# A change to a kernel

A Trainium2 kernel in raw Bass. Each change is traced through the code before it is run; then its result is given, and at the end why.

## The inputs

The reference program's inputs, by name, type and shape:

~~~text
x: float32 [32, 112, 256]
ctx_1024: float32 [32, 375, 256]
mask_BxS2_bk1: bool [32, 375]
L0_attn_q_a: float32 [16, 256, 64]
L0_attn_q_b: float32 [16, 64, 16]
L0_attn_k_a: float32 [16, 256, 64]
L0_attn_k_b: float32 [16, 64, 16]
L0_attn_v_w: float32 [256, 256]
L0_attn_v_b: float32 [256]
L0_attn_o_w: float32 [256, 256]
L0_attn_o_b: float32 [256]
L0_xattn_Wq: float32 [256, 512]
L0_xattn_Wkv: float32 [256, 1024]
L0_xattn_Wo: float32 [512, 256]
L0_xattn_ln_x_g: float32 [256]
L0_xattn_ln_x_b: float32 [256]
L0_xattn_ln_l_g: float32 [256]
L0_xattn_ln_l_b: float32 [256]
L0_xattn_ln_o_g: float32 [256]
L0_xattn_ln_o_b: float32 [256]
L0_ffn_router_w: float32 [256, 8]
L0_ffn_router_b: float32 [8]
L0_ffn_W1: float32 [8, 256, 128]
L0_ffn_b1: float32 [8, 128]
L0_ffn_W2: float32 [8, 128, 256]
L0_ffn_b2: float32 [8, 256]
L1_attn_W_DQ: float32 [256, 64]
L1_attn_W_UQ: float32 [64, 256]
L1_attn_W_QR: float32 [64, 128]
L1_attn_W_DKV: float32 [256, 64]
L1_attn_W_UK: float32 [64, 256]
L1_attn_W_UV: float32 [64, 256]
L1_attn_W_KR: float32 [256, 8]
L1_attn_W_O: float32 [256, 256]
L1_xattn_Wq: float32 [256, 256]
L1_xattn_Wk: float32 [256, 256]
L1_xattn_Wv: float32 [256, 256]
L1_xattn_Wo: float32 [256, 256]
L1_xattn_bo: float32 [256]
L1_ffn_wq: float32 [256, 256]
L1_ffn_wk: float32 [256, 256]
L1_ffn_wv: float32 [256, 256]
L1_ffn_wp: float32 [256, 256]
L1_ffn_wo: float32 [256, 256]
L1_ffn_ln1_g: float32 [256]
L1_ffn_ln1_b: float32 [256]
L1_ffn_ln2_g: float32 [256]
L1_ffn_ln2_b: float32 [256]
L1_ffn_sel_w: float32 [256, 32]
L1_ffn_keys: float32 [32, 256, 128]
L1_ffn_values: float32 [32, 128, 256]
~~~

## The kernel

This version passes the check below. Parts that the changes do not touch are left out, as marked.

~~~python
from contextlib import ExitStack
import numpy as np
import concourse.bass as bass
from concourse import mybir
F32 = mybir.dt.float32
U8 = mybir.dt.uint8
ACT = mybir.ActivationFunctionType
ALU = mybir.AluOpType
AX_X = mybir.AxisListType.X
P = 128
T = 112
D = 256
DC = D // P
H = 16
HD = D // H
SLOT = 32
HS = P // SLOT
HG = H // HS
# ... lines 19 to 22 left out
XH, XD = 8, 64
# ... lines 24 to 26 left out
RP = 2 * T - 1
RPW = RP + 1
EPS = 1e-5
# ... lines 30 to 77 left out
def bc(ap, axis, n):
    v = ap.unsqueeze(axis)
    shape = list(v.shape)
    shape[axis] = n
    return v.to_broadcast(shape)
class Chain:
    def __init__(self, eng, sem, once=None):
        self.eng, self.sem, self.once = eng, sem, once
# ... lines 86 to 101 left out
    def link(self, ins):
        self.eng.wait_ge(self.sem, self.inc(ins))
    def link_apart(self, ins):
        ins.then_inc(self.once, 1)
        self.eng.wait_ge(self.once, 1)
        self.eng.sem_clear(self.once)
def over(eng, n, body, chain=None):
# ... lines 109 to 125 left out
def at_least(eng, sem, n):
    if not isinstance(n, int) or n > 0:
        eng.wait_ge(sem, n)
# ... lines 129 to 150 left out
def decoder(nc, t):
    NB = t["x"].shape[0]
    whole = ExitStack()
    with whole:
        def allocators(stack, tag):
            def sb(name, shape, dt=F32):
                return stack.enter_context(nc.sbuf_tensor(f"{tag}_{name}", shape, dt))
            def psum(name, shape=(P, 512)):
                return stack.enter_context(nc.psum_tensor(f"{tag}_{name}", list(shape), F32))
# ... lines 160 to 165 left out
            def sem(name):
                sems.append(nc.alloc_semaphore(f"{tag}_{name}"))
                return sems[-1]
            return sb, psum, sem
        sb, _, _ = allocators(whole, "g")
        X = sb("residual", [P, NB, D])
        C = sb("constants", [P, CONST_W])
        half = sb("minus_half", [P, 4])
        def const(name, parts=P):
            at, width = CONST[name]
            return C[0:parts, at:at + width]
        G = dict(NB=NB, X=X, constants=C, const=const, half=half, alloc=allocators, t=t)
# ... lines 178 to 195 left out
    t, NB = G["t"], G["NB"]
    sb, _, sem = G["alloc"](stack, "w0")
    W = dict(wq=sb("wq", [P, DC, D]), wk=sb("wk", [P, DC, D]), wv=sb("wv", [P, DC, D]),
             wo=sb("wo", [P, HG, D]), vb=sb("vb", [P, D]),
             xq=sb("xq", [P, DC, 512]), xkv=sb("xkv", [P, DC, 1024]), xo=sb("xo", [P, 4, D]),
             lnx=sb("lnx", [P, 2, DC]), lnl=sb("lnl", [P, 2, DC]), lno=sb("lno", [P, 2, D]))
# ... lines 202 to 209 left out
        sbt, psum, sem = G["alloc"](own, "p0")
        low = {n: (sbt(f"{n}a", [P, H // 2, D]), sbt(f"{n}b", [P, H // 2, 2 * HD])) for n in ("q", "k")}
        bank = [psum(f"bank{i}") for i in range(4)]
# ... lines 213 to 286 left out
def frames(eng, NB, body, chain=None, ahead=AHEAD, behind=BEHIND, turns=2):
# ... lines 288 to 304 left out
def attention(nc, G, stack, cfg):
    NB, const = G["NB"], G["const"]
    plan = cfg.plan
    U = plan.units
    sb, psum, sem = G["alloc"](stack, cfg.tag)
    scores = [psum("scores0"), psum("scores1")]
# ... lines 311 to 317 left out
    top, minus_top = sb("top", [P, 2, nh]), sb("minus_top", [P, 2, nh])
# ... lines 319 to 350 left out
    def _(sp):
        cfg.sync(sp)
    @block.gpsimd
    def _(pool):
        chain = Chain(pool, pool_chain)
# ... lines 356 to 361 left out
    def _(pe):
# ... lines 363 to 390 left out
    def _(act):
        cfg.act_start(act)
        def body(e, par):
            for s in range(U):
# ... lines 395 to 400 left out
                if unit(e, s, cfg.exp_lag):
# ... lines 402 to 407 left out
                    src = bounded[u % 2] if cfg.bounds else scores[u % 2]
                    for h in range(nh):
                        cols = slice(h * wk, (h + 1) * wk)
                        ins = nc.scalar.activation(probs[u % 2][0:T, cols], src[0:T, cols], ACT.Exp, scale=cfg.scale,
                                                   bias=minus_top[0:T, u % 2, h:h + 1],
# ... lines 413 to 423 left out
    def _(dve):
        chain = Chain(dve, dve_chain, once=dve_once)
# ... lines 426 to 450 left out
class Flow:
    def __init__(self, banks, steps, bankless=("stats", "scale", "scores", "bound", "exp"), ahead=AHEAD, behind=BEHIND, turns=2):
        self.banks, self.names, self.bankless = banks, [name for name, _ in steps], bankless
        self.ahead, self.behind, self.turns = ahead, behind, turns
        self.age = dict(steps)
        self.order = [name for name in self.names if name not in bankless]
        self.n = len(self.order)
    def spot_of(self, name, b):
        return self.order.index(name), b + self.age[name]
def stream(nc, G, stack, cfg):
    NB, plan = G["NB"], cfg.plan
    sb, psum, sem = G["alloc"](stack, cfg.tag)
    cfg.scores = psum("scores", (P, HS * 512))
# ... lines 464 to 471 left out
    def pieces(part, e, par, skip=None):
# ... lines 473 to 481 left out
    def _(sp):
        cfg.sync(sp)
    @block.gpsimd
    def _(pool):
# ... lines 486 to 488 left out
    def _(pe):
# ... lines 490 to 492 left out
    def _(act):
# ... lines 494 to 496 left out
    def _(dve):
        chain = Chain(dve, dve_chain, once=dve_once)
# ... lines 499 to 502 left out
        self.stats, self.mv = sb(f"stats{tag}", [P, 6]), sb(f"mv{tag}", [P, 2])
        self.var, self.rstd = sb(f"var{tag}", [P, 1]), sb(f"rstd{tag}", [P, 1])
        self.var_ready, self.rstd_ready = sem(f"var_ready{tag}"), sem(f"rstd_ready{tag}")
class Phase:
    pairs = False
    bounds = True
    scale = 1.0
# ... lines 510 to 512 left out
        self.nc, self.G, self.W = nc, G, W
        self.X, self.const = G["X"], G["const"]
        self.NB = G["NB"]
    def sync(self, sp):
        pass
    def pool_start(self, pool, chain):
        pass
# ... lines 520 to 525 left out
    def allocate_norm(self, sb, sem, tag=""):
        return Norm(sb, sem, tag)
    def norm_stats(self, n, src, chain):
        nc = self.nc
        chain.link_apart(nc.vector.bn_stats(n.stats[0:T, :], src))
        chain.link(nc.vector.bn_aggr(n.mv[0:T, :], n.stats[0:T, :]))
        nc.vector.tensor_scalar(n.var[0:T, :], n.mv[0:T, 1:2], EPS, None, ALU.add).then_inc(n.var_ready, 1)
    def norm_power(self, pool, n, b):
        pool.wait_ge(n.var_ready, b + 1)
        self.nc.gpsimd.tensor_tensor(n.rstd[0:T, :], n.var[0:T, :], self.G["half"][0:T, 0:1],
                                     ALU.pow).then_inc(n.rstd_ready, 1)
    def norm_scale(self, dve, n, b, dst, src):
        dve.wait_ge(n.rstd_ready, b + 1)
        return self.nc.vector.tensor_scalar(dst, src, n.mv[0:T, 0:1], n.rstd[0:T, :], ALU.subtract, ALU.mult)
    def end_pe(self, pe, name, b, par, c, e, wo):
        nc, ring = self.nc, self.ring
        bank = ring.claim(pe, c, e)
# ... lines 543 to 574 left out
    def ready(self, eng, name, b, claimed=None):
        c, body = self.plan.spot_of(name, b)
        if claimed is None or (claimed - c) % self.ring.size:
            self.ring.emptied(eng, c, body)
# ... lines 579 to 586 left out
        for _, name in last.values():
# ... lines 588 to 597 left out
        bank = self.ring.claim(pe, c, body)
# ... lines 599 to 603 left out
    def pe_columns(self, pe, c, body, w, xT, b, wait):
        bank = self.ring.claim(pe, c, body)
        if wait:
            self.ready(pe, wait, b, c)
        for g in range(DC):
            for f in range(DC):
                ins = self.nc.tensor.matmul(bank[:, g * T:(g + 1) * T], w[:, f, g * P:(g + 1) * P], xT[:, f, :],
                                            start=(f == 0), stop=(f == DC - 1))
        self.ring.filled(ins, c)
    def pe_rows(self, pe, c, body, xT, w, rows):
        bank = self.ring.claim(pe, c, body)
        for f in range(DC):
            ins = self.nc.tensor.matmul(bank[0:rows, 0:w.shape[2]], xT[:, f, :], w[:, f, :],
                                        start=(f == 0), stop=(f == DC - 1))
        self.ring.filled(ins, c)
    def copy_out(self, act, c, body, dst, src_of):
        bank = self.ring.take(act, c, body)
        self.ring.freed(self.nc.scalar.activation(dst, src_of(bank), ACT.Copy), c)
class CausalAttention(Phase):
    tag = "a0"
    width, ck, nt, heads = HS * T, T, HS, HS
    scale = HD ** -0.5
    def __init__(self, nc, G, W):
        super().__init__(nc, G, W)
        self.plan = Plan(4, ["xT"], {0: ["q"], 1: ["stats", "scale", "k"], 2: ["v", "project"], 3: ["spread", "xT"]},
                         late=["project"])
    def allocate(self, sb, sem):
        self.norm = self.allocate_norm(sb, sem)
        self.xn, self.xT = sb("xn", [P, D]), sb("xT", [P, DC, T])
# ... lines 633 to 635 left out
        self.xn_ready = sem("xn_ready")
# ... lines 637 to 649 left out
        W = self.W
        if name == "xT":
            self.pe_transpose(pe, name, b, c, body, self.xn, self.xn_ready, b + 1)
        elif name in ("q", "k"):
# ... lines 654 to 675 left out
    def dve(self, dve, name, b, par, c, body, chain):
        nc, ring, X = self.nc, self.ring, self.X
# ... lines 678 to 692 left out
class LatentAttention(Phase):
    tag = "x0"
    scale = XD ** -0.5 * XD ** -0.5
    def __init__(self, nc, G, W):
        super().__init__(nc, G, W)
        self.plan = Flow(4, [("spread", 3), ("heads0", 3), ("s0", 2), ("q", 1), ("heads1", 3), ("s1", 2), ("k0", 1),
# ... lines 699 to 702 left out
                         bankless=("stats", "again", "scale", "finish", "inverse", "s0", "s1", "s2", "s3"))
    def allocate(self, sb, sem):
        self.norm, self.norm2 = self.allocate_norm(sb, sem), self.allocate_norm(sb, sem, "2")
# ... lines 706 to 714 left out
        self.xn, self.ctx_n = sb("xn", [P, D]), sb("ctx_n", [P, CC, D])
# ... lines 716 to 720 left out
        self.top, self.minus_top = sb("top", [P, 2, 2]), sb("minus_top", [P, 2, 2])
# ... lines 722 to 728 left out
        self.xn_ready, self.ctx_ready = sem("xn_ready"), sem("ctx_ready")
        self.mask_used, self.set_up = sem("mask_used"), sem("set_up")
# ... lines 731 to 738 left out
    def pool_start(self, pool, chain):
        pool.memset(self.ones[:, :], 1.0).then_inc(self.ones_ready, 1)
        pool.wait_ge(self.ones_ready, 1)
        pool.memset(self.keep[:, S2:XK - 1], BIG).then_inc(self.set_up, 1)
        pool.memset(self.keep[:, XK - 1:XK], -BIG).then_inc(self.set_up, 1)
        pool.memset(self.kv[:, :, XK - 1:XK], 0.0).then_inc(self.set_up, 1)
    def pool(self, pool, name, b, par, chain):
        if name == "stats":
            self.norm_power(pool, self.norm, b)
            pool.wait_ge(self.cvar_ready, b + 1)
            self.nc.gpsimd.tensor_tensor(self.crstd[0:CK, :], self.cvar[0:CK, :], self.G["half"][0:CK, 0:CC],
                                         ALU.pow).then_inc(self.crstd_ready, 1)
# ... lines 751 to 754 left out
        elif name == "inverse":
            pool.wait_ge(self.inverse_ready, b + 1)
            self.reuse(pool, "spread", b)
            self.nc.gpsimd.tensor_tensor(self.inverse_wide[0:T, :, :], bc(self.inverse[0:T, :], 2, XD),
                                         self.ones[0:T, :].unsqueeze(2).to_broadcast([T, XH, XD]),
                                         ALU.mult).then_inc(self.wide_ready, 1)
    def pe(self, pe, name, b, par, c, body):
        nc, ring, W = self.nc, self.ring, self.W
# ... lines 763 to 780 left out
        elif name in ("k0", "k1", "k2", "k3"):
# ... lines 782 to 790 left out
        elif name in ("v0", "v1", "v2", "v3"):
# ... lines 792 to 797 left out
        elif name in ("s0", "s1", "s2", "s3"):
# ... lines 799 to 803 left out
            for i in range(2):
                half = slice(XD * i, XD * (i + 1))
# ... lines 806 to 817 left out
        elif name in ("heads0", "heads1"):
            bank = ring.claim(pe, c, body)
            half = int(name[5])
# ... lines 821 to 850 left out
    def act(self, act, name, b, par, c, body):
        nc, ring, W = self.nc, self.ring, self.W
        if name in ("ctx0", "ctx1"):
            f = int(name[3])
            bank = ring.take(act, c, body)
            ring.freed(nc.scalar.activation(self.kv[:, f, 0:S2], bank[:, 0:S2], ACT.Identity,
                                            bias=W["lnx"][:, 1, f:f + 1], scale=W["lnx"][:, 0, f:f + 1]), c)
        elif name == "lat":
            bank = ring.take(act, c, body)
            for f in range(DC):
                ins = nc.scalar.activation(self.kv[:, f, S2:S2 + T], bank[:, f * T:(f + 1) * T], ACT.Identity,
                                           bias=W["lnl"][:, 1, f:f + 1], scale=W["lnl"][:, 0, f:f + 1])
# ... lines 863 to 865 left out
        elif name in ("k0", "k1", "k2", "k3"):
            self.copy_out(act, c, body, self.k[par][:, int(name[1]), :], lambda bank: bank[:, 0:XK])
        elif name in ("v0", "v1", "v2", "v3"):
# ... lines 869 to 871 left out
        elif name in ("s0", "s1", "s2", "s3"):
            m = int(name[1])
            act.wait_ge(self.tops_ready, b * 4 + m + 1)
            for i in range(2):
# ... lines 876 to 878 left out
                nc.scalar.activation(self.probs[u % 4][0:T, :], self.held[m % 2][0:T, i, :], ACT.Exp, scale=self.scale,
                                     bias=self.minus_top[0:T, m % 2, i:i + 1],
# ... lines 881 to 888 left out
    def arrived(self, eng):
        eng.wait_ge(self.W["cross"]["loaded"], 16 * len(self.W["cross"]["loads"]))
    def pe_start(self, pe):
        self.arrived(pe)
    def act_start(self, act):
        self.arrived(act)
        act.wait_ge(self.set_up, 3)
    def dve_start(self, dve, chain):
        self.arrived(dve)
        dve.wait_ge(self.set_up, 3)
    def dve(self, dve, name, b, par, c, body, chain):
        nc, ring, X = self.nc, self.ring, self.X
        ctx = self.ctx[par]
        if name == "stats":
            self.norm_stats(self.norm, X[0:T, b, :], chain)
            dve.wait_ge(self.ctx_loaded[par], loads(b, par))
# ... lines 905 to 910 left out
            nc.vector.tensor_scalar(self.cvar[0:CK, :], self.cmv[0:CK, :, 1], EPS, None,
                                    ALU.add).then_inc(self.cvar_ready, 1)
        elif name in ("s0", "s1", "s2", "s3"):
            m = int(name[1])
            if m == 0:
                dve.wait_ge(self.mask_loaded[par], loads(b, par))
                nc.vector.tensor_scalar(self.keep[0:T, 0:S2], self.mask[par][0:T, :], 2 * BIG, -BIG,
                                        ALU.mult, ALU.add).then_inc(self.mask_used, 1)
# ... lines 919 to 922 left out
            nc.vector.scalar_tensor_tensor(
                self.held[m % 2][0:T, :, :],
                self.scores[0:T, 1024 * (m % 2):1024 * (m % 2 + 1)].rearrange("t (i c) -> t i c", c=512)[:, :, 0:XK], -BIG,
                bc(self.keep[0:T, :], 1, 2), ALU.max, ALU.min).then_inc(self.scores_free, 1)
            dve.wait_ge(self.scores_free, n + 1)
            chain.link(nc.vector.tensor_reduce(self.top[0:T, m % 2, :], self.held[m % 2][0:T, :, :], AX_X, ALU.max))
            nc.vector.tensor_scalar(self.minus_top[0:T, m % 2, :], self.top[0:T, m % 2, :], -self.scale, None,
                                    ALU.mult).then_inc(self.tops_ready, 1)
# ... lines 931 to 941 left out
        elif name == "scale":
            self.norm_scale(dve, self.norm2, b, self.xn[0:T, :], self.xn[0:T, :]).then_inc(self.xn_ready, 1)
# ... lines 944 to 947 left out
        elif name in ("heads0", "heads1"):
            half = int(name[5])
# ... lines 950 to 961 left out
        elif name == "finish":
            project, at = self.plan.spot_of("project", b)
            bank = ring.take(dve, project, at)
            dve.wait_ge(self.out_norm.rstd_ready, b + 1)
# ... lines 966 to 973 left out
def load_context(phase, sp, before_reuse, masks=None):
    ctx = phase.G["t"]["ctx_1024"]
    def load(b, par, before):
# ... lines 977 to 980 left out
        if masks is not None:
            sp.dma_start(phase.mask[par][0:T, :], masks[b].partition_broadcast(T)).then_inc(phase.mask_loaded[par], 16)
# ... lines 983 to 990 left out
def loads(b, par):
    if isinstance(b, int):
        return 16 * (b // 2 + 1)
    return (b - par) * 8 + 16
# ... lines 995 to 1001 left out
        bank = self.ring.claim(pe, c, body)
# ... lines 1003 to 1009 left out
        bank = self.ring.claim(pe, c, body)
# ... lines 1011 to 1016 left out
        bank = self.ring.claim(pe, c, body)
# ... lines 1018 to 1024 left out
        bank = self.ring.claim(pe, c, body)
# ... lines 1026 to 1038 left out
        bank = ring.take(dve, c, body)
# ... lines 1040 to 1045 left out
        bank = self.ring.take(dve, c, body)
        self.ring.freed(self.nc.vector.tensor_tensor(self.X[0:T, b, :], bank[0:T, 0:D], self.X[0:T, b, :], ALU.add), c)
class RotaryAttention(Streamed):
    tag = "a1"
    scale = 24 ** -0.5
    def __init__(self, nc, G, W):
        super().__init__(nc, G, W)
        self.plan = Flow(4, [("stats", 0), ("scores", 2), ("q", 1), ("turnk", 1), ("onT", 4), ("scale", 0), ("heads", 3),
                             ("bound", 2), ("kc", 1), ("xT", 0), ("turnq", 1), ("v", 1), ("c", 0), ("kr", 0), ("exp", 2),
                             ("project", 4), ("back", 3)])
    def allocate(self, sb, sem):
        self.norm = self.allocate_norm(sb, sem)
        self.allocate_end(sb, sem)
        self.xn, self.xT = sb("xn", [P, D]), sb("xT", [P, DC, T])
        self.c, self.kr, self.q_raw = sb("c", [P, T]), sb("kr", [P, T]), sb("q_raw", [P, HG, T])
        self.q_plain, self.q_turned = sb("q_plain", [P, HG, T]), sb("q_turned", [P, HG, T])
        self.kr_plain, self.kr_turned = sb("kr_plain", [P, T]), sb("kr_turned", [P, T])
        self.q = [sb(f"q{i}", [P, HG, T]) for i in range(2)]
        self.k = [sb(f"k{i}", [P, HG, T]) for i in range(2)]
# ... lines 1065 to 1071 stand in the diff
    def dve_start(self, dve, chain):
        for i in range(2):
            self.nc.vector.memset(self.v[i][:], 1.0).then_inc(self.set_up, 1)
# ... lines 1075 to 1084 stand in the diff
            pe.wait_ge(self.q_ready, b + 1)
            self.ready(pe, "kc", b)
            at_least(pe, self.clipped_ready, b)
            for g in range(HG):
                for a in range(HS):
                    slot = slice(SLOT * a, SLOT * (a + 1))
                    ins = nc.tensor.matmul(self.scores[0:T, 512 * a + g * T:512 * a + (g + 1) * T],
                                           self.k[par][slot, g, :], self.q[par][slot, g, :], start=True, stop=True)
            ins.then_inc(self.scored, 1)
        elif name == "xT":
            self.pe_transpose(pe, name, b, c, body, self.xn, self.xn_ready, b + 1)
        elif name in ("c", "kr"):
# ... lines 1097 to 1103 left out
        elif name in ("q", "kc"):
# ... lines 1105 to 1111 left out
        elif name in ("turnq", "turnk"):
            bank = ring.claim(pe, c, body)
            self.ready(pe, "q" if name == "turnq" else "kr", b)
            src = self.q_raw[:].rearrange("p g t -> p (g t)") if name == "turnq" else self.kr[:, :]
# ... lines 1116 to 1133 left out
    def act(self, act, name, b, par, c, body):
        if name == "xT":
            self.copy_out(act, c, body, self.xT[:].rearrange("p f t -> p (f t)"), lambda bank: bank[:, 0:DC * T])
        elif name in ("c", "kr"):
# ... lines 1138 to 1145 left out
        elif name == "exp":
            act.wait_ge(self.clipped_ready, b + 1)
            self.nc.scalar.activation(self.probsT[par][0:T, :, :], self.clipped[0:T, :, :], ACT.Exp,
                                      scale=self.scale).then_inc(self.exped, 1)
# ... lines 1150 to 1153 left out
    def dve(self, dve, name, b, par, c, body, chain):
        nc, ring, X, const = self.nc, self.ring, self.X, self.const
        if name == "stats":
            self.norm_stats(self.norm, X[0:T, b, :], chain)
        elif name == "scale":
            self.reuse(dve, "xT", b)
            self.norm_scale(dve, self.norm, b, self.xn[0:T, :], X[0:T, b, :]).then_inc(self.xn_ready, 1)
        elif name == "bound":
            dve.wait_ge(self.scored, b + 1)
            at_least(dve, self.exped, b)
            nc.vector.scalar_tensor_tensor(self.clipped[0:T, :, :],
                                           self.scores[0:T, :].rearrange("t (a c) -> t a c", c=512)[:, :, 0:HG * T], -80.0,
# ... lines 1166 to 1175 stand in the diff
            chain.link(nc.vector.tensor_tensor(self.kr_plain[:, :], self.kr[:, :], const("cosA"), ALU.mult))
            ring.freed(nc.vector.tensor_tensor(self.kr_turned[:, :], bank[:, 0:T], const("sinA"), ALU.mult), c)
            ring.emptied(dve, c, body)
            chain.link(nc.vector.tensor_tensor(self.kr_turned[:, :], self.kr_turned[:, :], self.kr_plain[:, :],
                                               ALU.add))
        elif name == "kc":
            bank = ring.take(dve, c, body)
            ring.freed(nc.vector.tensor_tensor(self.k[par][:], bank[:, 0:HG * T].rearrange("p (g t) -> p g t", g=HG),
                                               bc(self.kr_turned[:, :], 1, HG), ALU.add), c)
        elif name == "back":
            self.dve_back(dve, b, c, body, chain)
        elif name == "project":
            self.dve_project(dve, b, c, body)
class ContextAttention(Streamed):
    tag = "x1"
    scale = HD ** -0.5
    def __init__(self, nc, G, W):
        super().__init__(nc, G, W)
        self.plan = Flow(4, [("g0", 3), ("headsB", 5), ("back0", 5), ("tr0", 4), ("q", 1), ("k0", 1), ("g1", 3), ("k1", 1),
# ... lines 1195 to 1197 left out
                         bankless=("tr0", "tr1", "tr2", "g0", "g1", "g2", "g3", "rope", "stats", "scale"), ahead=8, behind=5, turns=3)
    def allocate(self, sb, sem):
        self.norm = self.allocate_norm(sb, sem)
        self.allocate_end(sb, sem)
        N = self.plan.turns
        self.ctx = [sb(f"ctx{i}", [P, CC, D]) for i in range(N)]
        self.ctxT = [sb(f"ctxT{i}", [P, DC, S2]) for i in range(N)]
        self.xn, self.xT = sb("xn", [P, D]), sb("xT", [P, DC, T])
# ... lines 1206 to 1209 left out
        self.top, self.top_wide = sb("top", [P, HG, HS]), sb("top_wide", [P, HG, P])
# ... lines 1211 to 1213 left out
        self.xn_ready, self.x_biased, self.turned, self.set_up = sem("xn_ready"), sem("x_biased"), sem("turned"), sem("set_up")
# ... lines 1215 to 1217 left out
    def sync(self, sp):
        NB, ctx = self.NB, self.G["t"]["ctx_1024"]
# ... lines 1220 to 1222 left out
        def place(b, par):
            sp.wait_ge(self.place_ready, b + 1)
            for half in range(2):
                for r in range(2):
                    for a in range(HS):
                        src = 64 * half + 8 * (HS * r + a)
                        dst = SLOT * a + 8 * half
                        sp.dma_start(self.slots[par][dst:dst + 8, r::2, :],
                                     self.kq[src:src + 8, :, :]).then_inc(self.slotted, 16)
        def body(e, par):
            N = self.plan.turns
# ... lines 1234 to 1240 left out
    def act_start(self, act):
        act.wait_ge(self.set_up, 3)
    def pe_start(self, pe):
        pe.wait_ge(self.set_up, 7)
    def dve_start(self, dve, chain):
        nc = self.nc
        for i in range(self.plan.turns):
            nc.vector.memset(self.v[i][:], 1.0).then_inc(self.set_up, 1)
        for i in range(self.plan.turns):
            nc.vector.tensor_copy(self.slots[i][:, :, 0:S2], bc(bc(self.const("row16"), 1, HG)[:, :, 0], 2, S2))
            nc.vector.memset(self.slots[i][:, :, S2:KQ], 0.0).then_inc(self.set_up, 1)
        nc.vector.memset(self.top_wide[:], 0.0).then_inc(self.set_up, 1)
        dve.wait_ge(self.set_up, 7)
# ... lines 1254 to 1262 left out
        nc, ring, W = self.nc, self.ring, self.W
# ... lines 1264 to 1292 left out
        elif name in ("ctx0", "ctx1"):
# ... lines 1294 to 1305 left out
        elif name in ("k0", "k1"):
# ... lines 1307 to 1314 left out
        elif name in ("v0", "v1", "v2"):
            i = int(name[1])
            self.pe_rows(pe, c, body, self.ctxT[par][:, :, i * CK:(i + 1) * CK], W["cv"], CK)
        elif name in ("headsA", "headsB"):
# ... lines 1319 to 1331 left out
        elif name in ("back0", "back1"):
# ... lines 1333 to 1349 left out
    def act(self, act, name, b, par, c, body):
# ... lines 1351 to 1357 left out
        elif name in ("k0", "k1"):
# ... lines 1359 to 1364 left out
        elif name in ("v0", "v1", "v2"):
            self.copy_out(act, c, body, self.v[par][0:CK, int(name[1]), :, 0:HD],
                          lambda bank: bank[0:CK, 0:D].rearrange("t (h d) -> t h d", h=H))
        elif name[0:2] == "tr":
# ... lines 1369 to 1372 left out
            self.nc.scalar.activation(self.probsT[0:CK, i, :, :],
                                      self.scores[0:CK, :].rearrange("t (a c) -> t a c", c=512)[:, :, 0:HG * T], ACT.Exp,
                                      scale=self.scale).then_inc(self.exped, 1)
        elif name in ("headsA", "headsB"):
# ... lines 1377 to 1381 left out
    def bank_free(self, pe, name, b):
# ... lines 1383 to 1389 left out
        else:
# ... lines 1391 to 1395 left out
            else:
                pe.wait_ge(self.maxed, (b + 1) * HG + i + 1)
    def dve(self, dve, name, b, par, c, body, chain):
        nc, ring, X, const = self.nc, self.ring, self.X, self.const
        if name == "stats":
            self.norm_stats(self.norm, X[0:T, b, :], chain)
        elif name == "scale":
            self.reuse(dve, "xT", b)
            self.norm_scale(dve, self.norm, b, self.xn[0:T, :], X[0:T, b, :]).then_inc(self.xn_ready, 1)
            nc.vector.tensor_tensor(X[0:T, b, :], X[0:T, b, :], self.W["cb"][0:T, :], ALU.add).then_inc(self.x_biased, 1)
        elif name in ("g0", "g1", "g2", "g3"):
            g = int(name[1])
            dve.wait_ge(self.scored, b * HG + g + 1)
# ... lines 1409 to 1411 left out
            if g == HG - 1:
                dve.wait_ge(self.maxed, b * HG + HG)
                self.reuse(dve, "put", b)
                wide = self.top_wide[0:T, :, :].rearrange("t g (a s) -> t g a s", s=SLOT)[:, :, :, HD]
                nc.vector.tensor_scalar(wide, self.top[0:T, :, :], -1.0, None, ALU.mult).then_inc(self.wide_ready, 1)
        elif name == "rope":
# ... lines 1418 to 1422 left out
            nc.vector.tensor_tensor(self.kq[:], self.kq[:], self.kq_part[:], ALU.add).then_inc(self.turned, 1)
# ... lines 1424 to 1428 left out
        elif name in ("back0", "back1"):
            k = int(name[4])
            bank = ring.take(dve, c, body)
            out = bank[0:T, 0:2 * P].rearrange("t (h s) -> t h s", s=SLOT)
            sums = self.head_sums[0:T, 8 * k:8 * (k + 1)]
            chain.link(nc.vector.reciprocal(sums, out[:, :, HD]))
            if k == 0:
                self.reuse(dve, "onT", b)
            ring.freed(nc.vector.tensor_tensor(self.normed[0:T, 8 * k:8 * (k + 1), :], out[:, :, 0:HD], bc(sums, 2, HD),
                                               ALU.mult), c)
        elif name == "project":
            dve.wait_ge(self.x_biased, b + 1)
            self.dve_project(dve, b, c, body)
class RelativeAttention(Streamed):
    tag = "r1"
# ... lines 1444 to 1471 stand in the diff
        def shift(b, par):
            for c in range(3):
                if c < 2:
                    sp.wait_ge(self.placed[c], b + 1)
                    sp.dma_start(self.scratch[par][c], self.by_position[0:T, c, :, :]).then_inc(self.written[c], 16)
                if c > 0:
                    sp.wait_ge(self.written[c - 1], b * 16 + 16)
# ... lines 1479 to 1516 stand in the diff
                        rows = slice(SLOT * j, SLOT * (j + 1))
                        at = 512 * j + (2 * f + p) * T
                        ins = nc.tensor.matmul(self.scores[0:T, at:at + T], self.q[par][rows, p, f, :], self.k[par][rows, f, :],
                                               start=True, stop=True)
            ins.then_inc(self.scored, 1)
        elif name in ("pos0", "pos1"):
# ... lines 1523 to 1529 stand in the diff
                for j in range(HS):
                    rows = slice(SLOT * j, SLOT * (j + 1))
                    at = 512 * j + p * RPW
                    ins = nc.tensor.matmul(self.scores[0:T, at:at + RPW], self.q[par][rows, p, f, :], W["pT"][rows, f, :],
                                           start=True, stop=True)
            ins.then_inc(self.filled[f], 1)
        elif name in ("f0", "f1", "f2", "f3"):
            j = int(name[1])
            bank = ring.claim(pe, c, body)
            pe.wait_ge(self.exped, b + 1)
            for i in range(4):
                ins = nc.tensor.transpose(bank[0:T, i * T:(i + 1) * T], self.probs[0:T, 4 * j + i, :],
                                          self.const("ident", T)[:, 0:T])
            ring.filled(ins, c)
        elif name == "heads":
            bank = ring.claim(pe, c, body)
            self.ready_all(pe, ("v", "f0", "f1", "f2", "f3"), b, c)
            for g in range(HG):
                for a in range(HS):
                    h = HS * g + a
                    j, i = (h % 8) // 2, 2 * (h // 8) + h % 2
                    ins = nc.tensor.matmul(bank[SLOT * a:SLOT * (a + 1), g * T:(g + 1) * T], self.v[par][0:T, h, :],
                                           self.probsT[0:T, j, i * T:(i + 1) * T], start=True, stop=True)
            ring.filled(ins, c)
        elif name == "back":
            self.pe_back(pe, b, c, body)
        elif name == "onT":
            self.pe_onT(pe, b, c, body)
        elif name == "project":
            self.pe_project(pe, b, c, body, W["ro"])
    def act(self, act, name, b, par, c, body):
        nc, ring = self.nc, self.ring
        if name == "xT":
# ... lines 1563 to 1569 stand in the diff
            self.copy_out(act, c, body, self.k[par][:].rearrange("p f t -> p (f t)"), lambda bank: bank[:, 0:DC * T])
# ... lines 1571 to 1578 stand in the diff
                                 self.scores[0:T, :].rearrange("t (j c) -> t j c", c=512)[:, :, 0:2 * RPW],
                                 ACT.Copy).then_inc(self.positioned[f], 1)
        elif name == "exp":
            act.wait_ge(self.lessened, b + 1)
            self.reuse(act, "f3", b)
            nc.scalar.activation(self.probs[0:T, :, :], self.biased[0:T, :, :], ACT.Exp, scale=self.scale).then_inc(self.exped, 1)
        elif name in ("f0", "f1", "f2", "f3"):
            j = int(name[1])
            if j == 0:
                self.reuse(act, "heads", b)
            self.copy_out(act, c, body, self.probsT[0:T, j, :], lambda bank: bank[0:T, 0:4 * T])
        elif name == "heads":
            self.act_heads(act, b, c, body)
        elif name == "onT":
            self.act_onT(act, b, c, body)
    def dve(self, dve, name, b, par, c, body, chain):
# ... lines 1595 to 1616 stand in the diff
                                    self.bias[par][0:T, :, :, :].rearrange("t f j k -> t j f k"), ALU.add).then_inc(self.added, 1)
        elif name == "top":
            dve.wait_ge(self.added, b + 1)
            nc.vector.tensor_reduce(self.tops[0:T, :], self.biased[0:T, :, :], AX_X, ALU.max).then_inc(self.topped, 1)
        elif name == "less":
            dve.wait_ge(self.topped, b + 1)
            nc.vector.tensor_tensor(self.biased[0:T, :, :], self.biased[0:T, :, :], bc(self.tops[0:T, :], 2, T),
                                    ALU.subtract).then_inc(self.lessened, 1)
        elif name == "back":
            self.dve_back(dve, b, c, body, chain)
        elif name == "project":
            bank = ring.take(dve, c, body)
            ring.freed(nc.vector.tensor_tensor(S[0:T, b, :], bank[0:T, 0:D], S[0:T, b, :], ALU.add), c)
def layer1_weights(nc, G, stack):
    t = G["t"]
    sb, _, sem = G["alloc"](stack, "w1")
    W = dict(ac=sb("ac", [P, DC, P]), akr=sb("akr", [P, DC, P]), aq=sb("aq", [P, H * SLOT]),
             akc=sb("akc", [P, H * SLOT]), av=sb("av", [P, D]), ao=sb("ao", [P, DC, D]),
             cq=sb("cq", [P, DC, D]), ck=sb("ck", [P, DC, D]), cv=sb("cv", [P, DC, D]), co=sb("co", [P, DC, D]), cb=sb("cb", [P, D]),
             rq=sb("rq", [P, DC, D]), rk=sb("rk", [P, DC, D]), rv=sb("rv", [P, DC, D]), ro=sb("ro", [P, DC, D]),
             rln=sb("rln", [P, 2, DC]), pT=sb("pT", [P, DC, RPW]), wp=sb("wp", [P, DC, D]))
    R = 64
    rows = lambda name: t[name].rearrange("(c p) n -> p c n", p=P)
    loads = [(W["ac"][:, :, 0:R], rows("L1_attn_W_DQ")), (W["ac"][:, :, R:2 * R], rows("L1_attn_W_DKV")),
# ... lines 1641 to 1644 left out
    heads = lambda tile, a, b: tile[a:b, :].rearrange("p (h s) -> p h s", s=SLOT)
# ... lines 1646 to 1650 left out
    for name, source in (("cq", "x_qT"), ("ck", "x_kT")):
        for f in range(DC):
            for c in range(DC):
                for half in range(2):
                    at = c * P + 64 * half
                    src = t[source][f * P:(f + 1) * P, c * P:(c + 1) * P].rearrange("p (h i d) -> p h i d", i=2, d=8)
# ... lines 1657 to 1659 left out
    return W, dict(loads=loads + slots, zero=[W[n] for n in ("akr", "aq", "akc", "av")],
                   zeroed=sem("zeroed"), loaded=sem("loaded"))
def finish_layer1(nc, G, W, ahead):
    with ExitStack() as own:
        _, psum, sem = G["alloc"](own, "p1")
# ... lines 1665 to 1669 left out
        def _(pe):
            pe.wait_ge(ahead["loaded"], 16 * len(ahead["loads"]))
# ... lines 1672 to 1677 left out
        def _(dve):
# ... lines 1679 to 1684 left out
def expert_weights(nc, G, stack, layer):
    t = G["t"]
    E = (8, 32)[layer]
    sb, _, sem = G["alloc"](stack, f"e{layer}")
    M = dict(layer=layer, E=E, up=sb("up", [P, DC, E, P]), down=sb("down", [P, E, D]), route=sb("route", [P, DC, E]))
# ... lines 1690 to 1702 left out
    M["groups"] = [dict(loads=some(a, a + 4), loaded=sem(f"loaded{a}")) for a in range(0, E, 4)]
    M["small"] = dict(loads=small, loaded=sem("small"))
    everything = dict(loads=small + some(0, E), zero=[], loaded=sem("everything"))
# ... lines 1706 to 1710 left out
def experts(nc, G, M):
    layer, E = M["layer"], M["E"]
    K = (2, 4)[layer]
    NB, X, const = G["NB"], G["X"], G["const"]
    SRC = (X, G.get("S2"))[layer]
    Q = 4
    NC = NB // Q
    with ExitStack() as stack:
# ... lines 1719 to 1725 left out
        stats, mv = sb("stats", [P, Q, 6]), sb("mv", [P, Q, 2])
        var, rstd = sb("var", [P, Q]), sb("rstd", [P, Q])
        xn = sb("xn", [P, Q, D])
        xT = [sb(f"xT{i}", [P, DC, Q * T]) for i in range(2)]
# ... lines 1730 to 1732 left out
        more, equal, run, again = sb("more", [P, Q, E]), sb("equal", [P, Q, E]), sb("run", [P, Q, E]), sb("again", [P, Q, E])
        gate = [sb(f"gate{i}", [P, Q, E]) for i in range(2)]
        gatesT = sb("gatesT", [P, Q * T])
        var_ready, rstd_ready, xn_ready = sem("var_ready"), sem("rstd_ready"), sem("xn_ready")
        logits_ready, score_ready, gate_ready = sem("logits_ready"), sem("score_ready"), sem("gate_ready")
        hidden_full, hidden_ready = sem("hidden_full"), sem("hidden_ready")
        out_full, added = sem("out_full"), sem("added")
# ... lines 1740 to 1763 left out
        def _(sp):
            if layer == 1:
                for part in [M["small"]] + M["groups"]:
                    for dst, src in part["loads"]:
                        sp.dma_start(dst, src).then_inc(part["loaded"], 16)
                for c in range(NC):
                    sp.wait_ge(added, (c + 1) * E * Q)
                    sp.dma_start(G["t"]["out"].rearrange("b t d -> t b d")[:, c * Q:(c + 1) * Q, :],
                                 X[0:T, c * Q:(c + 1) * Q, :]).then_inc(stored, 16)
                sp.wait_ge(stored, 16 * NC)
        def arrived(eng, part):
            eng.wait_ge(part["loaded"], 16 * len(part["loads"]))
# ... lines 1776 to 1778 left out
        def _(pool):
# ... lines 1780 to 1782 left out
            def piece(name, c, par):
                if name == "stats":
                    pool.wait_ge(var_ready, c + 1)
                    nc.gpsimd.tensor_tensor(rstd[0:T, :], var[0:T, :], G["half"][0:T, 0:Q],
                                            ALU.pow).then_inc(rstd_ready, 1)
            driver(pool, piece, lambda c, par, e: None)
        @block.tensor
        def _(pe):
            small_arrived(pe)
            def piece(name, c, par):
                if name in ("xT0", "xT1"):
                    f = int(name[2])
                    bank = ring.claim(pe, *spot(name, c))
                    pe.wait_ge(xn_ready, c + 1)
# ... lines 1797 to 1858 left out
        def _(act):
            small_arrived(act)
            def piece(name, c, par):
                if name in ("xT0", "xT1"):
# ... lines 1863 to 1866 left out
                    else:
                        ins = nc.scalar.activation(xT[par][:, f, :], bank[:, 0:Q * T], ACT.Identity,
                                                   bias=M["ln"][:, 1, f:f + 1], scale=M["ln"][:, 0, f:f + 1])
# ... lines 1870 to 1883 left out
            def work(c, par, e):
                def hide(e):
# ... lines 1886 to 1888 left out
                    if layer == 0:
                        ins = nc.scalar.activation(hidden[e % 2][:, :], hidden_bank[e % 2][:, 0:Q * T], ACT.Gelu,
                                                   bias=M["b1"][:, e:e + 1])
# ... lines 1892 to 1900 left out
        def _(dve):
# ... lines 1902 to 1919 left out
            def piece(name, c, par):
                if name == "stats":
# ... lines 1922 to 1927 left out
                    nc.vector.tensor_scalar(var[0:T, :], mv[0:T, :, 1], EPS, None, ALU.add).then_inc(var_ready, 1)
                elif name == "scale":
                    dve.wait_ge(rstd_ready, c + 1)
# ... lines 1931 to 1933 left out
                    ins.then_inc(xn_ready, 1)
# ... lines 1935 to 2017 left out
~~~

## The check

Each version is built for the chip and then run in the instruction-level simulator with its race detector on. The run must end, and the outputs must be finite and agree with the reference within bounds. A version can fail by a data race, a semaphore race, a deadlock, NaN or inf, wrong values, a read of memory that it has not written, or a refusal by the build. The simulator fills memory that was never written with NaN and refuses most reads of bytes that still belong to an earlier tile.

## Change 1, to the kernel above

~~~diff
--- before.py
+++ after.py
@@ -1065,7 +1065,7 @@
         self.v = [sb(f"v{i}", [P, H, SLOT]) for i in range(2)]
         self.clipped = sb("clipped", [P, HS, HG * T])
         self.probsT = [sb(f"probsT{i}", [P, HS, HG * T]) for i in range(2)]
-        self.xn_ready, self.plain_ready, self.q_ready = sem("xn_ready"), sem("plain_ready"), sem("q_ready")
+        self.xn_ready, self.q_ready = sem("xn_ready"), sem("q_ready")
         self.set_up, self.scored, self.clipped_ready, self.exped = sem("set_up"), sem("scored"), sem("clipped_ready"), sem("exped")
     def act_start(self, act):
         act.wait_ge(self.set_up, 2)
@@ -1075,10 +1075,6 @@
     def pool(self, pool, name, b, par, chain):
         if name == "stats":
             self.norm_power(pool, self.norm, b)
-        elif name == "q":
-            self.ready(pool, "q", b)
-            self.nc.gpsimd.tensor_tensor(self.q_plain[:], self.q_raw[:], bc(self.const("cosA"), 1, HG),
-                                         ALU.mult).then_inc(self.plain_ready, 1)
     def pe(self, pe, name, b, par, c, body):
         nc, ring, W = self.nc, self.ring, self.W
         if name == "scores":
@@ -1166,10 +1162,10 @@
                                            bc(const("keep1T", T), 1, HS), ALU.max, ALU.min).then_inc(self.clipped_ready, 1)
         elif name == "turnq":
             bank = ring.take(dve, c, body)
+            chain.link(nc.vector.tensor_tensor(self.q_plain[:], self.q_raw[:], bc(const("cosA"), 1, HG), ALU.mult))
             ring.freed(nc.vector.tensor_tensor(self.q_turned[:], bank[:, 0:HG * T].rearrange("p (g t) -> p g t", g=HG),
                                                bc(const("sinA"), 1, HG), ALU.mult), c)
             ring.emptied(dve, c, body)
-            dve.wait_ge(self.plain_ready, b + 1)
             nc.vector.tensor_tensor(self.q[par][:], self.q_turned[:], self.q_plain[:], ALU.add).then_inc(self.q_ready, 1)
         elif name == "turnk":
             bank = ring.take(dve, c, body)
@@ -1444,28 +1440,33 @@
     scale = HD ** -0.5
     def __init__(self, nc, G, W):
         super().__init__(nc, G, W)
-        self.plan = Flow(4, [("stats", 0), ("q", 1), ("scores", 2), ("k", 1), ("again", 0), ("f0", 3), ("f1", 3), ("pos0", 1),
-                             ("top", 2), ("f2", 3), ("f3", 3), ("scale", 0), ("heads", 3), ("v", 1), ("onT", 4), ("pos1", 1),
-                             ("less", 2), ("back", 3), ("exp", 2), ("project", 4), ("xT", 0)],
-                         bankless=("stats", "again", "scale", "scores", "top", "less", "exp", "pos0", "pos1"))
+        self.plan = Flow(4, [("stats", 0), ("q", 1), ("f0", 4), ("add", 3), ("scores", 3), ("f1", 4), ("f2", 4), ("f3", 4), ("k", 1),
+                             ("scale", 0), ("onT", 5), ("copy0", 1), ("pos0", 1), ("heads", 4), ("top", 3), ("xT", 0),
+                             ("again", 0), ("v", 1), ("less", 3), ("copy1", 1), ("pos1", 1), ("exp", 3), ("back", 4),
+                             ("project", 5)],
+                         bankless=("stats", "scale", "again", "scores", "add", "top", "less", "exp", "pos0", "pos1", "copy0", "copy1"),
+                         ahead=8, behind=5, turns=3)
     def allocate(self, sb, sem):
         self.allocate_end(sb, sem)
-        self.norm, self.norm2 = self.allocate_norm(sb, sem), self.allocate_norm(sb, sem, "2")
-        self.xn, self.xT = sb("xn", [P, D]), sb("xT", [P, DC, T])
-        self.q = [sb(f"q{i}", [P, 2, DC, T]) for i in range(2)]
-        self.k = [sb(f"k{i}", [P, DC, T]) for i in range(2)]
-        self.v = [sb(f"v{i}", [P, H, SLOT]) for i in range(2)]
+        N = self.plan.turns
+        self.norm = self.allocate_norm(sb, sem)
+        self.square, self.eps, self.rstd2 = sb("square", [P, 1]), sb("eps", [P, 1]), sb("rstd2", [P, 1])
+        self.eps_set, self.powered, self.rstd2_ready = sem("eps_set"), sem("powered"), sem("rstd2_ready")
+        self.xn, self.xT = sb("xn", [P, D]), [sb(f"xT{i}", [P, DC, T]) for i in range(N)]
+        self.q = [sb(f"q{i}", [P, 2, DC, T]) for i in range(N)]
+        self.k = [sb(f"k{i}", [P, DC, T]) for i in range(N)]
+        self.v = [sb(f"v{i}", [P, H, SLOT]) for i in range(N)]
         self.by_position = sb("by_position", [P, 2, 8, RPW])
-        self.bias = [sb(f"bias{i}", [P, 2, 4, 2 * T]) for i in range(2)]
+        self.bias = [sb(f"bias{i}", [P, 2, 4, 2 * T]) for i in range(N)]
         self.biased, self.probs = sb("biased", [P, H, T]), sb("probs", [P, H, T])
         self.tops = sb("tops", [P, H])
         self.probsT = sb("probsT", [P, 4, 4 * T])
-        self.scratch = [[self.nc.dram_tensor(f"by_position_{i}_{c}", [T, 8, RPW], F32).ap() for c in range(2)] for i in range(2)]
+        self.scratch = [[self.nc.dram_tensor(f"by_position_{i}_{c}", [T, 8, RPW], F32).ap() for c in range(2)] for i in range(N)]
         self.positioned = [sem(f"positioned{c}") for c in range(2)]
         self.filled = [sem(f"filled{c}") for c in range(2)]
         self.placed = [sem(f"placed{c}") for c in range(2)]
         self.written = [sem(f"written{c}") for c in range(2)]
-        self.bias_loaded = [[sem(f"bias_loaded{i}_{c}") for c in range(2)] for i in range(2)]
+        self.bias_loaded = [sem(f"bias_loaded{c}") for c in range(2)]
         self.xn_ready, self.set_up, self.scored, self.added = sem("xn_ready"), sem("set_up"), sem("scored"), sem("added")
         self.topped, self.lessened, self.exped = sem("topped"), sem("lessened"), sem("exped")
     def sync(self, sp):
@@ -1479,38 +1480,54 @@
                     s = self.scratch[par][c - 1]
                     src = bass.AP(s.tensor, s.offset + T - 1, [(8 * RPW - 1, T), (RPW, 8), (1, T)])
                     sp.dma_start(self.bias[par][0:T, c - 1, :, :].rearrange("t j (p k) -> t (j p) k", k=T),
-                                 src).then_inc(self.bias_loaded[par][c - 1], 16)
-        shift(0, 0)
-        shift(1, 1)
-        with sp.Fori(0, (self.NB - 2) // 2) as it:
-            shift(it * 2 + 2, 0)
-            shift(it * 2 + 3, 1)
+                                 src).then_inc(self.bias_loaded[c - 1], 16)
+        N = self.plan.turns
+        for b in range(self.NB % N):
+            shift(b, b)
+        with sp.Fori(0, self.NB // N) as it:
+            for k in range(N):
+                shift(it * N + (self.NB % N + k), (self.NB + k) % N)
     def act_start(self, act):
-        act.wait_ge(self.set_up, 2)
+        act.wait_ge(self.set_up, self.plan.turns)
+    def pool_start(self, pool, chain):
+        pool.memset(self.eps[:], EPS).then_inc(self.eps_set, 1)
     def dve_start(self, dve, chain):
-        for i in range(2):
+        for i in range(self.plan.turns):
             self.nc.vector.memset(self.v[i][:], 1.0).then_inc(self.set_up, 1)
     def pool(self, pool, name, b, par, chain):
+        n, gp = self.norm, self.nc.gpsimd
         if name == "stats":
-            self.norm_power(pool, self.norm, b)
-        elif name == "again":
-            self.norm_power(pool, self.norm2, b)
-        elif name in ("pos0", "pos1"):
-            c = int(name[3])
+            self.norm_power(pool, n, b)
+            if isinstance(b, int) and b == 0:
+                pool.wait_ge(self.eps_set, 1)
+            pool.wait_ge(n.rstd_ready, b + 1)
+            gp.tensor_tensor(self.square[0:T, :], n.rstd[0:T, :], n.rstd[0:T, :], ALU.mult).then_inc(self.powered, 1)
+            pool.wait_ge(self.powered, b * 3 + 1)
+            gp.tensor_tensor(self.square[0:T, :], self.square[0:T, :], n.mv[0:T, 1:2], ALU.mult).then_inc(self.powered, 1)
+            pool.wait_ge(self.powered, b * 3 + 2)
+            gp.tensor_tensor(self.square[0:T, :], self.square[0:T, :], self.eps[0:T, :], ALU.add).then_inc(self.powered, 1)
+            pool.wait_ge(self.powered, b * 3 + 3)
+            gp.tensor_tensor(self.rstd2[0:T, :], self.square[0:T, :], self.G["half"][0:T, 0:1],
+                             ALU.pow).then_inc(self.rstd2_ready, 1)
+        elif name in ("copy0", "copy1"):
+            c = int(name[4])
             pool.wait_ge(self.positioned[c], b + 1)
-            at_least(pool, self.added, b - 1)
+            if c == 0:
+                at_least(pool, self.added, b - 2)
+            at_least(pool, self.bias_loaded[c], b * 16)
             pool.sem_inc(self.placed[c], 1)
     def pe(self, pe, name, b, par, c, body):
         nc, ring, W = self.nc, self.ring, self.W
         if name == "xT":
             self.pe_transpose(pe, name, b, c, body, self.xn, self.xn_ready, b + 1)
         elif name in ("q", "k"):
-            self.pe_columns(pe, c, body, W["r" + name], self.xT, b, "xT" if name == "q" else None)
+            self.pe_columns(pe, c, body, W["r" + name], self.xT[par], b, "xT" if name == "q" else None)
         elif name == "v":
-            self.pe_rows(pe, c, body, self.xT, W["rv"], T)
+            self.pe_rows(pe, c, body, self.xT[par], W["rv"], T)
         elif name == "scores":
             self.ready(pe, "k", b)
-            pe.wait_ge(self.positioned[1], b + 1)
+            pe.wait_ge(self.positioned[1], b + 2 if not isinstance(b, int) else min(b + 2, self.NB))
+            at_least(pe, self.added, b)
             for f in range(DC):
                 for p in range(2):
                     for j in range(HS):
@@ -1523,7 +1540,8 @@
             f = int(name[3])
             if f == 0:
                 self.ready(pe, "q", b)
-                at_least(pe, self.added, b)
+                at_least(pe, self.positioned[1], b)
+                at_least(pe, self.added, b - 1)
             else:
                 pe.wait_ge(self.positioned[0], b + 1)
             for p in range(2):
@@ -1563,7 +1581,7 @@
             ln = self.W["rln"]
             bank = ring.take(act, c, body)
             for f in range(DC):
-                ins = nc.scalar.activation(self.xT[:, f, :], bank[:, f * T:(f + 1) * T], ACT.Identity,
+                ins = nc.scalar.activation(self.xT[par][:, f, :], bank[:, f * T:(f + 1) * T], ACT.Identity,
                                            bias=ln[:, 1, f:f + 1], scale=ln[:, 0, f:f + 1])
             ring.freed(ins, c)
         elif name == "k":
@@ -1571,8 +1589,8 @@
         elif name == "v":
             self.copy_out(act, c, body, self.v[par][0:T, :, 0:HD],
                           lambda bank: bank[0:T, 0:D].rearrange("t (h d) -> t h d", h=H))
-        elif name in ("pos0", "pos1"):
-            f = int(name[3])
+        elif name in ("copy0", "copy1"):
+            f = int(name[4])
             act.wait_ge(self.filled[f], b + 1)
             at_least(act, self.written[f], b * 16)
             nc.scalar.activation(self.by_position[0:T, f, :, :].rearrange("t (j p) r -> t j (p r)", p=2),
@@ -1595,22 +1613,22 @@
         nc, ring, X, S = self.nc, self.ring, self.X, self.G["S2"]
         if name == "stats":
             self.norm_stats(self.norm, X[0:T, b, :], chain)
+        elif name == "scale":
+            chain.link(self.norm_scale(dve, self.norm, b, S[0:T, b, :], X[0:T, b, :]))
         elif name == "again":
-            chain.link_apart(self.norm_scale(dve, self.norm, b, S[0:T, b, :], X[0:T, b, :]))
-            self.norm_stats(self.norm2, S[0:T, b, :], chain)
-        elif name == "scale":
             self.reuse(dve, "xT", b)
-            self.norm_scale(dve, self.norm2, b, self.xn[0:T, :], S[0:T, b, :]).then_inc(self.xn_ready, 1)
+            dve.wait_ge(self.rstd2_ready, b + 1)
+            nc.vector.tensor_scalar(self.xn[0:T, :], S[0:T, b, :], self.rstd2[0:T, :], None, ALU.mult).then_inc(self.xn_ready, 1)
         elif name == "q":
             bank = ring.take(dve, c, body)
             for p in range(2):
                 ins = nc.vector.tensor_scalar(self.q[par][:, p, :, :].rearrange("p f t -> p (f t)"), bank[:, 0:DC * T],
                                               self.const("parity")[:, p:p + 1], None, ALU.mult)
             ring.freed(ins, c)
-        elif name == "scores":
+        elif name == "add":
             dve.wait_ge(self.scored, b + 1)
             for f in range(2):
-                dve.wait_ge(self.bias_loaded[par][f], loads(b, par))
+                dve.wait_ge(self.bias_loaded[f], b * 16 + 16)
             at_least(dve, self.exped, b)
             nc.vector.tensor_tensor(self.biased[0:T, :, :].rearrange("t (j f p) k -> t j f (p k)", j=4, f=2),
                                     self.scores[0:T, :].rearrange("t (j c) -> t j c", c=512)[:, :, 0:4 * T].rearrange("t j (f k) -> t j f k", f=2),
~~~

### Trace

1. Hunks in order.
   - Rotary `allocate`: `plain_ready` goes.
   - Rotary `pool`: the `q_plain` product goes. Rotary `dve` "turnq": that product moves to the Vector engine, linked, and the `plain_ready` wait goes.
   - Relative plan: new step order and ages, `copy0/copy1/add` added, `turns=3`.
   - `allocate`: `q`, `k`, `v`, `bias`, `xT` and DRAM `scratch` become three deep; `norm2` is replaced by `square`, `eps`, `rstd2` and three semaphores; `bias_loaded` becomes one per half.
   - `sync`: loop by 3. Starts: `set_up` 3, `eps` memset.
   - `pool`: arithmetic for the second norm, and the gates for `placed`.
   - `pe`: waits on `positioned`, `added`. `act`: `xT[par]`, copies renamed. `dve`: `scale`, `again`, `add`.

2. Rotary. Is `q_raw` complete when DVE reads it? `ring.take` for turnq follows PE's turnq fill, which follows `self.ready(pe, "q", b)`, so ACT has finished. The sum then reads `q_plain` after `chain.link` and `q_turned` after `ring.emptied(dve, c, body)`. Both inputs are complete.

3. Can ACT overwrite `q_raw` early? ACT's guard lines are left out. The bank order is q0, turnk1, onT2, heads3, kc4, xT5, turnq6, v7, c8, kr9, project10, back11 in list terms. With project and back swapped as printed (project, back), spot 10 reuses spot 6's bank. PE claims spot 10 before filling the next q at spot 12. Spot 6 is freed by an instruction issued after the linked product, so `q_raw` has been read by then.

4. Relative, bank order: q0, f0 1, f1 2, f2 3, f3 4, k5, onT6, heads7, xT8, v9, back10, project11; n = 12. Does `ready(pe,"xT",b,c)` in q still wait? (0-8)%4 is 0, so the explicit wait is skipped. The claim for q(b) at spot 12(b+1) waits for spot 12b+8 to be freed, and that is xT(b). The order is carried by the claim. k and v follow on PE.

5. PSUM `scores`. PE order in trip e: scores(e-3), pos0(e-1), pos1(e-1).
   - pos0(0), trip 1: no wait but q. copy0 reads, pos1(0) waits `positioned[0]` 1.
   - pos0(1), trip 2: `positioned[1]` ≥ 1.
   - scores(0), trip 3: `positioned[1]` ≥ 2, so copy1(1) is finished.
   - pos0(2), trip 3: `added` ≥ 1, which is add(0), and `positioned[1]` ≥ 2.
   - Middle, b=10: scores(10) at trip 13 needs `positioned[1]` 12 (copy1(11), trip 12) and `added` 10 (add(9)). pos0(12) needs `added` 11, i.e. add(10).
   - Last: `min(b + 2, self.NB)` asks NB, which copy1(NB-1) gives, if the tail bodies are ints. `behind=5` makes the tail static; the frames body is left out.
   
   Every change of user of these banks has a wait on its last reader.

6. Do these waits form a cycle? DVE add(e-3) stands before PE scores(e-3) in the list, but DVE waits on `scored` having done q(e-1). Before scores, PE needs q and f0(e-4). f0 needs exp(e-4) from trip e-1, and its claim needs v of trip e-1. f3 claims q's bank, which DVE freed before add. PE xT(e) waits `xn_ready` from DVE again(e), preceded on DVE only by add, scale and top(e-3), none needing heads or xT(e). Pool reaches stats(e) after copy1(e-2), whose bias wait is for shift(e-3). No edge points forward in a circle.

7. Three slots. v(b) is read by heads(b) in trip b+4, and v(b+3) is filled by PE later in the same trip, after heads. The Trainium skill's TensorE page says matmuls complete in program order, so ACT's write into `v[par]` comes after those reads. k(b+3) and q(b+3) are filled in trip b+4, after scores(b) in trip b+3. xT(b+3) in trip b+3 follows q, k, v(b) in trip b+1.

8. Bias and scratch. shift(b) overwrites the slot add(b-3) read. Pool copy0(b) waits `added` ≥ b-2, meaning add(0..b-3), before `placed[0]`; SP waits on that first, covering both halves. For scratch, `bias_loaded[c]` ≥ 16b means every earlier load has landed before store b.
   Can the single `bias_loaded[c]` be filled by mixed increments? Load b+1 starts only after `placed` b+2, which needs 16(b+1). One DMA per semaphore is in flight, so the partial-completion hazard described in the Trainium skill's DMA page does not arise. For `written[c]`, ACT's `written[f] ≥ 16b` gives the same.
   SP indices: static b = 0..NB%3-1, then b = 3·it+NB%3+k with slot (NB+k)%3 = b%3. Every body is served once.

9. Pool norm. `eps` is written and waited at b=0. `square` products wait on `powered` 3b+1, 3b+2, 3b+3: for b=1 these are 4, 5, 6. `n.rstd` is waited on, and `mv` is complete before `var_ready`. Is `mv` overwritten early? DVE again(b) waits `rstd2_ready` b+1 before stats(b+1). `rstd2` (b+1) is written after `var_ready` b+2, issued on the FIFO Vector queue after again(b) with linked waits between. All operands are SBUF, legal for GpSimd.

10. Values: S has mean zero and variance var·rstd², so rstd2 = (var·rstd²+eps)^-0.5 reproduces the second norm. S is linked before again reads it. `xn` reuse waits for xT(b-1).

11. Other reuse: biased(b) waits `exped` ≥ b; exp waits f3(b-1) in the same trip, earlier; probsT waits heads(b-1) from the trip before. `set_up` 3 matches three memsets. The stream's `pool_start` call is in left-out lines; LatentAttention, also a Flow phase, depends on it.

12. Space: q +1792, k +896, v +2048, bias +7168, xT +1792 bytes, about 13.4 KiB per partition. CONST_W is left out, so the total cannot be formed; this is a residual risk.

13. Weighing: no fault was found. The riskiest new access is PE's interleaved use of the `scores` banks, closed by `pe.wait_ge(self.positioned[1], b + 2 ...)` together with `at_least(pe, self.added, b - 1)`. The forecast is that the version passes, with space and the unseen frame driver as the remaining doubts.

Verdict before the run: it passes the check (chance of passing: 84 in 100).

### Result

The version passed the check. It also gave the right result on a Trainium2 chip.

## Why change 1 passed

A near version failed with a data race:

~~~text
RaceCondition: Single-core race (core 0)
WRITE(r1_xT) without proper synchronization with prior op READ(r1_xT) which is PE instruction #12889, but this WRITE is only synchronized with PE instructions through #12888.
Prior Instruction I-12018 :  PE Matmult wait:S[r1_ring_free1]>=5 out=[dt.float32@r1_ring1_set:[[512, 112], [1, 256]]] in=[dt.float32@w1_rv_set:[[512, 128], [1, 256]], dt.float32@r1_xT_set:[[224, 128], [1, 112]]] start_tensor_calc=True stop_tensor_calc=False tile_size=(128, 128) tile_position=(0, 0) 
[cut]
~~~

From that version to this one:

~~~diff
--- before.py
+++ after.py
@@ -1453,5 +1453,5 @@
         self.square, self.eps, self.rstd2 = sb("square", [P, 1]), sb("eps", [P, 1]), sb("rstd2", [P, 1])
         self.eps_set, self.powered, self.rstd2_ready = sem("eps_set"), sem("powered"), sem("rstd2_ready")
-        self.xn, self.xT = sb("xn", [P, D]), sb("xT", [P, DC, T])
+        self.xn, self.xT = sb("xn", [P, D]), [sb(f"xT{i}", [P, DC, T]) for i in range(N)]
         self.q = [sb(f"q{i}", [P, 2, DC, T]) for i in range(N)]
         self.k = [sb(f"k{i}", [P, DC, T]) for i in range(N)]
@@ -1522,7 +1522,7 @@
             self.pe_transpose(pe, name, b, c, body, self.xn, self.xn_ready, b + 1)
         elif name in ("q", "k"):
-            self.pe_columns(pe, c, body, W["r" + name], self.xT, b, "xT" if name == "q" else None)
+            self.pe_columns(pe, c, body, W["r" + name], self.xT[par], b, "xT" if name == "q" else None)
         elif name == "v":
-            self.pe_rows(pe, c, body, self.xT, W["rv"], T)
+            self.pe_rows(pe, c, body, self.xT[par], W["rv"], T)
         elif name == "scores":
             self.ready(pe, "k", b)
@@ -1541,4 +1541,5 @@
             if f == 0:
                 self.ready(pe, "q", b)
+                at_least(pe, self.positioned[1], b)
                 at_least(pe, self.added, b - 1)
             else:
@@ -1581,5 +1582,5 @@
             bank = ring.take(act, c, body)
             for f in range(DC):
-                ins = nc.scalar.activation(self.xT[:, f, :], bank[:, f * T:(f + 1) * T], ACT.Identity,
+                ins = nc.scalar.activation(self.xT[par][:, f, :], bank[:, f * T:(f + 1) * T], ACT.Identity,
                                            bias=ln[:, 1, f:f + 1], scale=ln[:, 0, f:f + 1])
             ring.freed(ins, c)
~~~

The place most easily broken is `xT`. In the new plan ("xT", 0) stands before ("v", 1), so in trip e PE first transposes xT(e), which lets ACT start to copy it out, and PE issues v(e-1), which still reads block e-1's data, only after that transpose. With one buffer, nothing makes ACT wait for that read. The rule comes from the code: `xT` has age 0, and its reader `v` has age 1 and a later place.

The line that keeps it right is `[sb(f"xT{i}", [P, DC, T]) for i in range(N)]`, with `self.xT[par]` in the reads and in ACT's write. xT(e) and v(e-1) then use different slots of three. A slot returns at xT(b+3), in trip b+3, after v(b) in trip b+1.

The near version had a single `r1_xT`. Its message names a read by a matmul with `w1_rv_set`, `stop_tensor_calc=False`, so a first half (f=0) of v. The write was ordered with PE only through #12888, while the read is #12889. Likely #12888 is the transpose that filled the bank ACT drained, directly before v on PE.

The near version also lacked `at_least(pe, self.positioned[1], b)`. The scores wait already asks as much from trip 3 on, so the line matters for pos0(1) in trip 2. Its removal alone was not run.

The trace in hindsight. The forecast was right. Step 7 decided it: xT(b+3) against q, k, v(b). It gave the return of a slot but did not name the near danger, xT(b+1) before v(b) in the same trip, and step 13 ranked the scores banks first.

Step 6 is false in "preceded on DVE only by add, scale and top(e-3)": stats(e) and q(e-1) also precede again(e), five steps in the printed plan. Neither needs xT(e), so its conclusion stands.

The other numbers recount, including 13,696 bytes in step 12. Steps 3, 5, 6 and 11 leaned on left-out lines (ACT's guards, the static tail, dispatch order, the `pool_start` call). The pass settles the doubts about space and the frame driver for this build.

To carry over. When a software-pipelined plan is reordered, check for each single buffer whether the next block's producer now stands before an older block's last reader in the same trip; if so, give it a slot per block in flight or, where that reader is on another engine than the producer, a wait on that reader that closes no cycle.
